# A change to a kernel

A Trainium2 kernel in raw Bass. Each change is traced through the code before it is run; then its result is given, and at the end why.

## The inputs

From the reference program:

~~~python
kernel_name = 'mk_vit_tower_cls_d1_tok_img1024_r4_28602a'
~~~

The reference program's inputs, by name, type and shape:

~~~text
x: float32 [8, 512, 256, 4]
cls_tok: float32 [1, 1, 256]
L0_tok_weight: float32 [256, 4]
L0_tok_weighted_sum: float32 [256, 256]
L0_attn_WQ: float32 [256, 256]
L0_attn_WK: float32 [256, 256]
L0_attn_WV: float32 [256, 256]
L0_attn_WO: float32 [256, 256]
L0_ffn_router_w: float32 [256, 8]
L0_ffn_router_b: float32 [8]
L0_ffn_w1: float32 [8, 256, 64]
L0_ffn_w2: float32 [8, 64, 1024]
L0_ffn_lin2_w: float32 [1024, 256]
L0_ffn_lin2_b: float32 [256]
~~~

## The kernel

This version passes the check below. Parts that the changes do not touch are left out, as marked.

~~~python
from contextlib import ExitStack
import concourse.bass as bass
from concourse import mybir
ALU = mybir.AluOpType
ACT = mybir.ActivationFunctionType
AX_X = mybir.AxisListType.X
F32 = mybir.dt.float32
BF16 = mybir.dt.bfloat16
P = 128
B, S, IN, DD = 8, 512, 256, 4
D, NH, DK = 256, 16, 16
NE, RK, F = 8, 64, 1024
NT = S // P
KX = IN * DD // P
HT = D // P
NC = NE * RK // P
NF = F // P
CHUNKS = 4 * NT
EPS = 1e-5
MASKED = -1e30
Q_PART = (0, 0, 1, 1, 0, 2)
K_PART = (0, 1, 0, 1, 2, 0)
STACK = DK * len(Q_PART)
MAX_UNITS = [(qt, h, n) for qt, n in ((0, 4), (1, 2), (2, 1), (3, 1)) for h in range(0, NH, n)]
EXP_UNITS = [[(j, 1) for j in range(4)], [(j, 1) for j in range(4)], [(0, 2), (2, 2)], [(0, 4)]]
N_EXP = 4 * sum(len(u) for u in EXP_UNITS)
S_CLS, S_W1, S_MAX = 0, 1, NT
S_MT = S_MAX + len(MAX_UNITS)
S_EXP = S_MT + 1
S_USES = S_EXP + N_EXP
MAX_FROM = 1
SLOTS = 3
CONSTS = 20
def tok_uses(t):
    return [("xt", t, 0), ("xt", t, 1), ("tok", t)]
UP_USES = [("zt1", 0), ("zt1", 1), ("qk", 0)]
def tail_uses(new, tiles):
    def filler(*uses):
        return list(uses) if new else []
# ... lines 40 to 59 left out
PRO_ORDER = (
# ... lines 61 to 64 left out
BODY_ORDER = W2_USES + attention_uses(True) + tail_uses(True, NT)
LAST_ORDER = W2_USES + attention_uses(False) + tail_uses(False, NT)
BODY_USES = len(BODY_ORDER)
assert BODY_USES % SLOTS == 0 and S_USES % SLOTS == 0
OFFSET = {"pro": {u: n for n, u in enumerate(PRO_ORDER)},
# ... lines 70 to 72 left out
def wait(eng, sem, value):
    if isinstance(value, int) and value <= 0:
        return
    eng.wait_ge(sem, value)
def first(b):
    return isinstance(b, int) and b == 0
def brought_up(nb):
    return ("pro", 0) if first(nb) else ("body", nb - 1)
def tail_of(b):
    if isinstance(b, int):
        return ("pro", 0) if b == 0 else ("body", b - 1) if b < B else ("last", B - 1)
    return ("body", b - 1)
def units_of(c):
    n = S_EXP + sum(len(EXP_UNITS[k % NT]) for k in range(c))
    return [(n + i, j, w) for i, (j, w) in enumerate(EXP_UNITS[c % NT])]
class Steps:
    def __init__(self, eng, sem):
        self.eng, self.sem, self.base, self.n = eng, sem, 0, 0
    def __call__(self, ins):
        self.n += 1
        ins.then_inc(self.sem, 1)
        self.eng.wait_ge(self.sem, self.base + self.n)
    def loop(self, turn, per):
        self.start = self.n
        self.base, self.n = self.start + turn * per, 0
    def end(self, turns, per):
        assert self.n == per, (self.n, per)
        self.base, self.n = 0, self.start + turns * per
def build(nc, x, cls_tok, weight, wsum, WQ, WK, WV, WO, rw, rb, w1, w2, lw, lb, out):
    ctx = ExitStack()
    with ctx:
        def sb(name, shape, dt=F32):
            return ctx.enter_context(nc.sbuf_tensor(name, shape, dt))
        def sem(name):
            return ctx.enter_context(nc.semaphore(name))
        bank = [ctx.enter_context(nc.psum_tensor(f"bank{i}", [P, 512], F32)) for i in range(8)]
        scratch = nc.dram_tensor("qk_parts", (3, 4 * P, S), BF16, kind="Internal").ap()
        ident = sb("ident", [P, P])
        identb = sb("identb", [P, P], BF16)
        maskq = sb("maskq", [P, P], BF16)
        maskk = sb("maskk", [P, P], BF16)
        spread4 = sb("spread4", [DD, P])
        headmask = sb("headmask", [P, HT, NH])
        lower = sb("lower", [P, NE, NE])
        minus_half = sb("minus_half", [P, NT])
        select = sb("select", [P, NH], BF16)
        w_sb = sb("w_sb", [P, HT, DD])
        wT = sb("wT", [DD, D])
        wtok = sb("wtok", [P, KX, D])
        wq = sb("wq", [P, HT, 2 * D])
        wv = sb("wv", [P, HT, D])
        wo = sb("wo", [P, HT, D])
        rw_sb = sb("rw_sb", [P, HT, NE])
        rb_sb = sb("rb_sb", [P, NE])
        w1_sb = sb("w1_sb", [P, HT, NE * RK])
        w2_sb = sb("w2_sb", [P, NC, F])
        lw_sb = sb("lw_sb", [P, NF, D])
        bias = sb("bias", [P, D])
        vcls = sb("vcls", [P, NH, DK + 1])
        kc = sb("kc", [P, HT])
        kblk = sb("kblk", [P, HT, NH])
        xin = sb("xin", [P, 2, IN * DD])
        xT = sb("xT", [P, 4, 4 * P])
        hn = sb("hn", [P, NT, D])
        hc = sb("hc", [P, NT, D])
        x1 = sb("x1", [P, NT, D])
# ... lines 139 to 144 left out
        veps = sb("veps", [P, NT])
        shift = sb("shift", [P, NT])
        rstd = sb("rstd", [P, NT])
        qT = sb("qT", [P, HT, S])
        parts = sb("parts", [P, 3, 4, S], BF16)
        qs = sb("qs", [P, NH, S], BF16)
        ks = sb("ks", [P, NH, S], BF16)
        va = sb("va", [P, NT, NH, 2 * DK])
        cs = sb("cs", [P, NT, NH])
        top = sb("top", [P, NT, NH])
        mhl = sb("mhl", [P, NT, 2 * NH], BF16)
        msum = sb("msum", [P, NT, NH])
        mT = sb("mT", [P, S], BF16)
        pcls = sb("pcls", [P, NT, NH])
        ocls = sb("ocls", [P, NT, NH, DK + 1])
        pt = sb("pt", [P, 2, 4, S])
        ot = sb("ot", [P, 2, S])
        num = sb("num", [P, NT, 4, DK + 1])
        rden = sb("rden", [P, NT, 4])
        at = sb("at", [P, NT, D])
        lgT = sb("lgT", [P, S])
        lg = sb("lg", [P, NT, NE])
        lmax = sb("lmax", [P, NT])
# ... lines 168 to 170 left out
        rank = sb("rank", [P, NT, NE])
        mw = sb("mw", [P, NT, NE])
        tm = sb("tm", [P, 2, NE * RK])
        tT = sb("tT", [P, NC, S])
        g = sb("g", [P, 3, S])
        wsT = g[:, 0, :].rearrange("p (a n) -> p a n", a=IN // P)
        ws_sb = g[:, 1, :].rearrange("p (a n) -> p a n", a=HT)
        spread = g[:, 2, :].rearrange("p (k n) -> p k n", k=4)
        wrep = ot[:, 0, 0:D]
        rest = tm
        s_full = [sem(f"s_full{i}") for i in range(SLOTS)]
        s_free = [sem(f"s_free{i}") for i in range(SLOTS)]
        d_full = [sem(f"d_full{i}") for i in range(SLOTS)]
        d_free = [sem(f"d_free{i}") for i in range(SLOTS)]
        tok_w, attn_w, cls_in, ffn_in, ffn_w, last_bias = (
            sem(n) for n in ("tok_w", "attn_w", "cls_in", "ffn_in", "ffn_w", "last_bias"))
# ... lines 187 to 189 left out
        identb_ready, stack_set, va_set = sem("identb_ready"), sem("stack_set"), sem("va_set")
# ... lines 191 to 201 left out
        pv_full, ot_ready = sem("pv_full"), sem("ot_ready")
        num_ready, at_ready = sem("num_ready"), sem("at_ready")
        x1b_ready = sem("x1b_ready")
        lexp = sem("lexp")
        g_used = sem("g_used")
        lin_full, out_ready, out_stored = sem("lin_full"), sem("out_ready"), sem("out_stored")
        def d_at(part, name, b):
            n = OFFSET[part][name]
            i, k = n % SLOTS, n // SLOTS
            return bank[5 + i], d_full[i], d_free[i], k if part == "pro" else b * (BODY_USES // SLOTS) + k
        def s_at(n, b):
            i, k = n % SLOTS, n // SLOTS
            if not first(b) or n >= S_MAX:
                k -= 1
            return bank[i], s_full[i], s_free[i], b * (S_USES // SLOTS) + k
        def written(eng, part, name, b):
            ps, full, free, k = d_at(part, name, b)
            eng.wait_ge(full, k + 1)
            return ps, free
        def taken(eng, part, name, b):
            ps, full, free, k = d_at(part, name, b)
            eng.wait_ge(free, k + 1)
        def scored(eng, n, b):
            ps, full, free, k = s_at(n, b)
            eng.wait_ge(full, k + 1)
            return ps, free
        def score_taken(eng, n, b):
            ps, full, free, k = s_at(n, b)
            eng.wait_ge(free, k + 1)
        def w1_at(part, t, b):
            if part == "pro" or t == NT - 1:
                return d_at(part, ("w1", t), b)
            return s_at(t, B) if part == "last" else s_at(S_W1 + t, b + 1)
        block = ctx.enter_context(nc.Block())
        @block.sync
        def _(sp):
            def load_x(b, t):
                if t >= 2:
                    written(sp, brought_up(b)[0], ("xt", t - 2, 1), brought_up(b)[1])
                elif not first(b):
                    written(sp, brought_up(b - 1)[0], ("xt", t + 2, 1), brought_up(b - 1)[1])
                sp.dma_start(xin[:, t % 2, :], x[b, t * P:(t + 1) * P, :]).then_inc(x_full[t % 2], 16)
            def stack(b):
                wait(sp, scr_r, 2 * len(Q_PART) * 16 * b)
                for p, ready in enumerate((first_ready, second_ready, third_ready)):
                    sp.wait_ge(ready, 4 * b + 4)
                    sp.dma_start(scratch[p].rearrange("(a r) t -> r a t", r=P), parts[:, p, :, :]).then_inc(scr_w, 16)
                if not first(b):
                    scored(sp, S_USES - 1, b - 1)
                sp.wait_ge(scr_w, 3 * 16 * b + 48)
                for j in range(len(Q_PART)):
                    rows = slice(DK * j, DK * j + DK)
                    q_part = scratch[Q_PART[j]][0:2 * P].rearrange("(h d) t -> d h t", d=DK)
                    k_part = scratch[K_PART[j]][2 * P:4 * P].rearrange("(h d) t -> d h t", d=DK)
                    sp.dma_start(qs[rows, :, :], q_part).then_inc(scr_r, 16)
                    sp.dma_start(ks[rows, :, :], k_part).then_inc(scr_r, 16)
            def store(b):
                sp.wait_ge(out_ready, 4 * b + 5)
                sp.dma_start(out[b, 1:, :].rearrange("(t p) d -> p t d", p=P), x1b[:, :, :]).then_inc(out_stored, 16)
            sp.dma_start(ws_sb[:, :, :], wsum.rearrange("(a p) i -> p a i", p=P)).then_inc(tok_w, 16)
            sp.dma_start(w_sb[:, :, :], weight.rearrange("(a p) d -> p a d", p=P)).then_inc(tok_w, 16)
            sp.dma_start(hc[:, 0, :], cls_tok[0].broadcast_to([P, D])).then_inc(cls_in, 16)
            load_x(0, 0)
            load_x(0, 1)
            sp.dma_start(wq[:, :, 0:D], WQ.rearrange("(k p) n -> p k n", p=P)).then_inc(attn_w, 16)
            sp.dma_start(wq[:, :, D:2 * D], WK.rearrange("(k p) n -> p k n", p=P)).then_inc(attn_w, 16)
            sp.dma_start(wv[:, :, :], WV.rearrange("(k p) n -> p k n", p=P)).then_inc(attn_w, 16)
            sp.dma_start(wo[:, :, :], WO.rearrange("(k p) n -> p k n", p=P)).then_inc(attn_w, 16)
            sp.dma_start(rw_sb[:, :, :], rw.rearrange("(k p) n -> p k n", p=P)).then_inc(ffn_in, 16)
            sp.dma_start(rb_sb[:, :], rb.rearrange("(a n) -> a n", a=1).broadcast_to([P, NE])).then_inc(ffn_in, 16)
            for k in range(HT):
                sp.dma_start(w1_sb[:, k, :].rearrange("p (e r) -> p e r", r=RK),
                             w1[:, k * P:(k + 1) * P, :].rearrange("e p r -> p e r")).then_inc(ffn_in, 16)
            sp.dma_start(bias[:, :], lb.rearrange("(a n) -> a n", a=1).broadcast_to([P, D])).then_inc(last_bias, 16)
            load_x(0, 2)
            load_x(0, 3)
            sp.dma_start(w2_sb[:, :, :], w2.rearrange("e r f -> (e r) f").rearrange("(c p) f -> p c f", p=P)).then_inc(ffn_w, 16)
            sp.dma_start(lw_sb[:, :, :], lw.rearrange("(c p) n -> p c n", p=P)).then_inc(ffn_w, 16)
            stack(0)
            def turn(b, new=True):
                if new:
                    load_x(b + 1, 0)
                    load_x(b + 1, 1)
                if first(b):
                    sp.wait_ge(out_ready, 1)
                    sp.dma_start(out[:, 0, :], x1b[0:B, 0, :]).then_inc(out_stored, 16)
                else:
                    store(b - 1)
                if new:
                    load_x(b + 1, 2)
                    load_x(b + 1, 3)
                    stack(b + 1)
# ... lines 294 to 297 left out
            store(B - 1)
            sp.wait_ge(out_stored, 16 * (B + 1))
        @block.gpsimd
        def _(pool):
            G = nc.gpsimd
# ... lines 303 to 337 left out
            def rsqrt(n, tiles):
                pool.wait_ge(var_ready, n + 1)
                G.tensor_tensor(rstd[:, 0:tiles], veps[:, 0:tiles], minus_half[:, 0:tiles], ALU.pow).then_inc(rstd_ready, 1)
# ... lines 341 to 369 left out
            def turn(part, b, new=True):
                cls_values(b)
                if new:
                    rsqrt(2 * b + 3, NT)
                    third_parts(b + 1, (0, 1))
                rsqrt(2 * b + 4 if new else 2 * b + 3, NT)
                if new:
                    third_parts(b + 1, (2, 3))
                add_bias(part, b, b + 1, NT)
# ... lines 379 to 383 left out
        def _(act):
            A = nc.scalar
            def copy(part, name, b, dst, src):
                ps, free = written(act, part, name, b)
                A.activation(dst, src(ps), ACT.Copy).then_inc(free, 1)
            def first_part(part, b, nb, i):
                if i == 0:
                    wait(act, scr_w, 48 * nb)
                ps, free = written(act, part, ("qk", i), b)
                if i < HT:
                    A.activation(qT[:, i, :], ps[:, :], ACT.Copy)
                A.activation(parts[:, 0, i, :], ps[:, :], ACT.Copy).then_inc(first_ready, 1)
            def second_part(part, b, i):
                taken(act, part, ("qk", i), b)
                A.activation(parts[:, 1, i, :], rest[:, i % 2, :], ACT.Copy).then_inc(second_ready, 1)
            def v_tiles(part, b, t):
                copy(part, ("v", t), b, va[:, t:t + 2, :, 0:DK], lambda ps: ps[:, :].rearrange("p (t h d) -> p t h d", t=2, d=DK))
            def tT_tile(part, b, t):
                copy(part, ("tt", t), b, tT[:, :, t * P:(t + 1) * P], lambda ps: ps[:, :].rearrange("p (c n) -> p c n", c=NC))
            def tail(part, b, nb, new, tiles):
                if new:
                    first_part(part, b, nb, 0)
                    first_part(part, b, nb, 1)
                    second_part(part, b, 0)
                    first_part(part, b, nb, 2)
                    second_part(part, b, 1)
                copy(part, ("att", 0), b, aT[:, 0, 0:tiles * P], lambda ps: ps[:, 0:tiles * P])
                if new:
                    second_part(part, b, 2)
                    first_part(part, b, nb, 3)
                    if part == "pro":
                        act.wait_ge(va_set, 1)
                    v_tiles(part, b, 0)
                    second_part(part, b, 3)
                if tiles == NT:
                    act.wait_ge(shift_ready, b + 1)
                    for t in (2, 3):
                        ins = A.activation(z[:, t, :], x1[:, t, :], ACT.Identity, scale=rstd[:, t:t + 1], bias=shift[:, t:t + 1])
                    ins.then_inc(z_late_ready, 1)
                if new:
                    v_tiles(part, b, 2)
                copy(part, ("zt2", 0), b, aT[:, 0, 0:tiles * P], lambda ps: ps[:, 0:tiles * P])
                copy(part, ("lt",), b, lgT[0:NE, 0:tiles * P], lambda ps: ps[0:NE, 0:tiles * P])
                taken(act, part, ("rt",), b)
                A.activation(lg[:, 0:tiles, :], lg[:, 0:tiles, :], ACT.Exp).then_inc(lexp, 1)
                for t in range(tiles):
                    tT_tile(part, b, t)
            def gelus(part, b, n):
                for f in range(NF):
                    if f < 3:
                        wait(act, lin_full, b)
                    else:
                        act.wait_ge(g_used, (NF - 1) * b + f - 2)
                    ps, free = written(act, part, ("w2", f), b)
                    A.activation(g[:, f % 3, 0:n], ps[:, 0:n], ACT.Gelu).then_inc(free, 1)
            def exps(b, c):
                q, kt = (c - 2) // NT, (c - 2) % NT
                if kt == NT - 1:
                    wait(act, pv_full, 4 * b + q + 1)
                else:
                    wait(act, pv_used, (CHUNKS - 4) * b + (NT - 1) * q + kt + 1)
                n = S - P * (c % NT)
                for u, j, w in units_of(c):
                    ps, free = scored(act, u, b)
                    A.activation(pt[:, c % 2, j:j + w, 0:n], ps[:, 0:w * n].rearrange("p (h n) -> p h n", h=w),
                                 ACT.Exp, scale=DK ** -0.5).then_inc(free, 1)
            def copy_h(b):
                part, turn_ = tail_of(b)
                taken(act, part, ("wo", 0 if first(b) else NT - 2), turn_)
                A.activation(hc[:, :, :], hn[:, :, :], ACT.Copy).then_inc(hc_ready, 1)
            def turn(part, b, n, new=True):
                copy_h(b)
                gelus(part, b, n)
                act.wait_ge(cs_ready, b + 1)
                wait(act, ocls_ready, b)
                A.activation(pcls[:, :, :], cs[:, :, :], ACT.Exp, scale=DK ** -0.5).then_inc(pcls_ready, 1)
                for c in range(CHUNKS):
                    exps(b, c)
                tail(part, b, b + 1, new, NT)
            for i in range(HT):
                copy("pro", ("ws", i), 0, wsT[:, i, :], lambda ps: ps[:, 0:D])
            copy("pro", ("wt",), 0, wT[:, :], lambda ps: ps[0:DD, 0:D])
            copy("pro", ("wrep",), 0, wrep, lambda ps: ps[:, 0:D])
            for ht in range(HT):
                copy("pro", ("czt", ht), 0, zT[:, ht, 0:P], lambda ps: ps[:, 0:P])
            copy("pro", ("ck",), 0, kc[:, :], lambda ps: ps[:, 0:HT * P].rearrange("p (a n) -> p a n", n=P)[:, :, 0])
            copy("pro", ("cv",), 0, vcls[:, :, 0:DK], lambda ps: ps[:, 0:D].rearrange("p (h d) -> p h d", d=DK))
            tail("pro", 0, 0, True, 1)
            turn("body", 0, P)
            with act.Fori(1, B - 1) as b:
                turn("body", b, S)
# ... lines 475 to 477 left out
        def _(dve):
            V = nc.vector
            step = Steps(dve, dve_step)
            def layer_norm(n, src, tiles, shared=False):
                even, odd = stats[:, 0:tiles, 0:3], stats[:, 0:tiles, 3:6]
                mean, dif, var = mv[:, 0, 0:tiles], mv[:, 1, 0:tiles], mv[:, 2, 0:tiles]
                V.tensor_tensor(mean, even[:, :, 1], odd[:, :, 1], ALU.add)
                V.tensor_tensor(dif, even[:, :, 1], odd[:, :, 1], ALU.subtract)
                step(V.tensor_tensor(var, even[:, :, 2], odd[:, :, 2], ALU.add))
                V.tensor_scalar(mean, mean, 0.5, None, ALU.mult)
                V.tensor_scalar(var, var, 1.0 / D, EPS, ALU.mult, ALU.add)
                step(V.scalar_tensor_tensor(out=dif, in0=dif, scalar=0.25, in1=dif, op0=ALU.mult, op1=ALU.mult))
                V.tensor_tensor(veps[:, 0:tiles], var, dif, ALU.add).then_inc(var_ready, 1)
                dve.wait_ge(rstd_ready, n + 1)
                if shared:
                    V.scalar_tensor_tensor(out=shift[:, :], in0=mean, scalar=-1.0, in1=rstd[:, :], op0=ALU.mult,
                                           op1=ALU.mult).then_inc(shift_ready, 1)
                for t in range(2 if shared else tiles):
                    ins = V.tensor_scalar(z[:, t, :], src[:, t, :], mv[:, 0, t:t + 1], rstd[:, t:t + 1], ALU.subtract, ALU.mult)
                ins.then_inc(z_ready, 1)
            def copy(part, name, b, dst, src):
                ps, free = written(dve, part, name, b)
                V.tensor_copy(dst, src(ps)).then_inc(free, 1)
            def take_x(part, b, t, half):
                copy(part, ("xt", t, half), b, xT[:, 2 * (t % 2) + half, :], lambda ps: ps[:, :])
            def take_h(part, b, t):
                if part != "pro" and t == 0:
                    dve.wait_ge(hc_ready, b + 1)
                copy(part, ("tok", t), b, hn[:, t, :], lambda ps: ps[:, 0:D])
                taken(dve, part, ("tok", t), b)
                step(V.bn_stats(stats[:, t, :], hn[:, t, :]))
            def split(part, b, nb, j):
                dve.wait_ge(first_ready, 4 * nb + j + 1)
                wait(dve, third_ready, 4 * nb + j - 1)
                ps, free = written(dve, part, ("qk", j), b)
                V.tensor_tensor(rest[:, j % 2, :], ps[:, :], parts[:, 0, j, :], ALU.subtract).then_inc(free, 1)
            def take_z(part, b):
                copy(part, ("zt1", 0), b, zT[:, 0, :], lambda ps: ps[:, :])
                copy(part, ("zt1", 1), b, zT[:, 1, :], lambda ps: ps[:, :])
            def take_group(b, q):
                dve.wait_ge(pv_full, 4 * b + q + 1)
                V.tensor_copy(ot[:, q % 2, :], bank[3 + q % 2][:, :]).then_inc(ot_ready, 1)
# ... lines 520 to 532 left out
            def router(part, b, j, tiles):
# ... lines 534 to 536 left out
                def over_experts(a):
                    return a[:, 0:tiles].rearrange("p (t a) -> p t a", a=1).broadcast_to([P, tiles, NE])
# ... lines 539 to 542 left out
                step(V.tensor_reduce(lmax[:, 0:tiles], own_lg, AX_X, ALU.max))
                V.tensor_tensor(own_lg, own_lg, over_experts(lmax), ALU.subtract).then_inc(free, 1)
                dve.wait_ge(lexp, j + 1)
                step(V.tensor_reduce(lsum[:, 0:tiles], own_lg, AX_X, ALU.add))
# ... lines 547 to 557 left out
                step(V.tensor_reduce(rank[:, 0:tiles, :], gt, AX_X, ALU.add))
                step(V.scalar_tensor_tensor(out=mw[:, 0:tiles, :], in0=rank[:, 0:tiles, :], scalar=2.0,
                                            in1=own_lg, op0=ALU.is_lt, op1=ALU.mult))
            def take_cls(nb):
                wait(dve, pcls_ready, nb)
                ps, free = scored(dve, S_CLS, nb)
                V.tensor_copy(cs[:, :, :], ps[:, 0:NT * NH].rearrange("p (t h) -> p t h", h=NH)).then_inc(free, 1)
            def tail(part, b, j, new, tiles):
                if tiles == NT:
                    take_group(b, 3)
                if new:
                    split(part, b, j, 0)
                    split(part, b, j, 1)
                if tiles == NT:
                    normalise(part, b, 3)
                if new:
                    split(part, b, j, 2)
                copy(part, ("att", 1), b, aT[:, 1, 0:tiles * P], lambda ps: ps[:, 0:tiles * P])
                if new:
                    split(part, b, j, 3)
                for t in range(0, tiles, 2):
                    w = min(2, tiles)
                    if part != "pro" and t == 0:
                        dve.wait_ge(hc_ready, b + 1)
                        dve.wait_ge(x1b_ready, b + 1)
                    ps, free = written(dve, part, ("wo", t), b)
                    V.tensor_tensor(x1[:, t:t + w, :], ps[:, 0:w * D].rearrange("p (t d) -> p t d", t=w), hc[:, t:t + w, :],
                                    ALU.add).then_inc(free, 1)
                    taken(dve, part, ("wo", t), b)
                    for i in range(t, t + w):
                        ins = V.bn_stats(stats[:, i, :], x1[:, i, :])
                    step(ins)
                n = {"pro": 2, "last": 2 * B + 1}[part] if part != "body" else 2 * b + 4
                layer_norm(n, x1, tiles, tiles == NT)
                copy(part, ("zt2", 1), b, aT[:, 1, 0:tiles * P], lambda ps: ps[:, 0:tiles * P])
                if new:
                    take_cls(j)
                    dve.wait_ge(third_ready, 4 * j + 4)
                router(part, b, j, tiles)
                for t in range(tiles):
                    if t >= 2:
                        written(dve, part, ("tt", t - 2), b)
                    ps, full, free, k = w1_at(part, t, b)
                    dve.wait_ge(full, k + 1)
                    V.tensor_tensor(tm[:, t % 2, :].rearrange("p (e r) -> p e r", r=RK), ps[:, :].rearrange("p (e r) -> p e r", r=RK),
                                    mw[:, t, :].rearrange("p (e a) -> p e a", a=1).broadcast_to([P, NE, RK]), ALU.mult).then_inc(free, 1)
            def finish(b, tiles):
                dve.wait_ge(lin_full, b + 1)
                dve.wait_ge(x1b_ready, b + 1)
                for t in range(tiles):
                    V.tensor_tensor(x1b[:, t, :], bank[3 + t // 2][:, D * (t % 2):D * (t % 2 + 1)], x1b[:, t, :], ALU.add).then_inc(out_ready, 1)
            def maxima(b):
                for i, (qt, h, w) in enumerate(MAX_UNITS):
                    n = P * (qt + 1)
                    ps, free = scored(dve, S_MAX + i, b)
                    V.tensor_reduce(top[:, qt, h:h + w], ps[:, 0:w * n].rearrange("p (h n) -> p h n", h=w), AX_X, ALU.max).then_inc(free, 1)
                for u in (S_CLS, S_MT - 3, S_MT - 2, S_MT - 1):
                    score_taken(dve, u, b)
                hi, lo = mhl[:, :, 0:NH], mhl[:, :, NH:2 * NH]
                step(V.tensor_tensor(top[:, :, :], top[:, :, :], cs[:, :, :], ALU.max))
                step(V.tensor_copy(hi, top[:, :, :]))
                V.tensor_tensor(lo, top[:, :, :], hi, ALU.subtract).then_inc(mhl_ready, 1)
                dve.wait_ge(mhl_ready, b + 1)
                step(V.tensor_tensor(msum[:, :, :], hi, lo, ALU.add))
                V.tensor_tensor(cs[:, :, :], cs[:, :, :], msum[:, :, :], ALU.subtract).then_inc(cs_ready, 1)
            def max_rows(b):
                ps, free = scored(dve, S_MT, b)
                V.tensor_copy(mT[STACK:P, :], ps[STACK:P, :]).then_inc(free, 1)
                score_taken(dve, S_MT, b)
            def spread_rows(q):
                V.tensor_copy(qs[STACK:P, 4 * q:4 * q + 4, :],
                              mT[STACK:P, :].rearrange("p (a t) -> p a t", a=1).broadcast_to([P - STACK, 4, S])).then_inc(qs_max, 1)
            def turn(part, b, tiles, new=True):
                maxima(b)
                max_rows(b)
                spread_rows(0)
                if new:
                    take_x(part, b, 0, 0)
                    take_x(part, b, 0, 1)
                spread_rows(1)
                finish(b, tiles)
                spread_rows(2)
                spread_rows(3)
                if new:
                    take_h(part, b, 0)
                    take_x(part, b, 1, 0)
                    take_x(part, b, 1, 1)
                for q in range(4):
                    if q:
                        take_group(b, q - 1)
                    if new and q + 1 < NT:
                        take_h(part, b, q + 1)
                    if new and q + 2 == NT:
                        layer_norm(2 * b + 3, hn, NT)
                    if new and q + 1 == NT:
                        take_z(part, b)
                    if q:
                        normalise(part, b, q - 1)
                    if new and q + 2 < NT:
                        take_x(part, b, q + 2, 0)
                        take_x(part, b, q + 2, 1)
                tail(part, b, b + 1, new, NT)
# ... lines 660 to 665 left out
            V.memset(va[:, :, :, DK:DK + 1], 1.0)
            V.memset(va[:, :, :, DK + 1:2 * DK], 0.0).then_inc(va_set, 1)
            V.memset(vcls[:, :, DK:DK + 1], 1.0).then_inc(vcls_ready, 1)
            V.tensor_copy(ks[STACK:P, :, :], select[STACK:P, :].rearrange("p (h a) -> p h a", a=1).broadcast_to([P - STACK, NH, S])).then_inc(stack_set, 1)
            taken(dve, "pro", ("wrep",), 0)
            for k in range(KX):
                ps, free = written(dve, "pro", ("wtok", k), 0)
                V.tensor_tensor(wtok[:, k, :], ps[:, 0:D], wrep, ALU.mult).then_inc(free, 1)
            taken(dve, "pro", ("ck",), 0)
            for ht in range(HT):
                ins = V.tensor_scalar(kblk[:, ht, :], headmask[:, ht, :], kc[:, ht:ht + 1], None, ALU.mult)
            ins.then_inc(kblk_ready, 1)
            taken(dve, "pro", ("cv",), 0)
            V.tensor_copy(at[:, 0, :].rearrange("p (h d) -> p h d", d=DK), vcls[:, :, 0:DK]).then_inc(vcls_ready, 1)
            for t in range(NT):
                take_x("pro", 0, t, 0)
                take_x("pro", 0, t, 1)
                take_h("pro", 0, t)
            layer_norm(1, hn, NT)
            take_z("pro", 0)
            tail("pro", 0, 0, True, 1)
            before = step.n
            turn("body", 0, 1)
            per = step.n - before
            with dve.Fori(1, B - 1) as b:
                step.loop(b - 1, per)
                turn("body", b, NT)
            step.end(B - 2, per)
            turn("last", B - 1, NT, False)
            finish(B, NT)
        @block.tensor
        def _(pe):
            T = nc.tensor
            def d_bank(part, name, b):
                ps, full, free, k = d_at(part, name, b)
                wait(pe, free, k)
                return ps, full
            def s_bank(n, b):
                ps, full, free, k = s_at(n, b)
                wait(pe, free, k)
                return ps, full
# ... lines 707 to 732 left out
            def project(part, name, b, lhs, rhs, width):
                ps, full = d_bank(part, name, b)
                for k in range(HT):
                    ins = T.matmul(ps[:, 0:width], lhs(k), rhs(k), start=(k == 0), stop=(k == HT - 1))
                ins.then_inc(full, 1)
# ... lines 738 to 743 left out
                def qk0():
                    both(part, "zt1", b)
                    qk_tile(part, b, 0)
                def after_norm():
                    pe.wait_ge(z_ready, 2 if part == "pro" else 2 * b + 4)
                    zt1(0)
                return [after_norm, lambda: zt1(1), qk0]
            def nothing():
                pass
            def qk_tile(part, b, j):
                project(part, ("qk", j), b, lambda k: wq[:, k, j * P:(j + 1) * P], lambda k: zT[:, k, :], S)
# ... lines 755 to 760 left out
            def both(part, name, b):
                taken(pe, part, (name, 0), b)
                taken(pe, part, (name, 1), b)
# ... lines 764 to 783 left out
            def tail(part, b, new, tiles):
                if tiles == NT:
                    values(b, CHUNKS - 1)
                if new:
                    qk_tile(part, b, 1)
                if tiles == NT:
                    back(part, b, 3)
                if new:
                    qk_tile(part, b, 2)
                if tiles == NT:
                    pe.wait_ge(at_ready, 4 * b + 4)
                else:
                    pe.wait_ge(vcls_ready, 2)
                transpose_tiles(part, "att", b, at, tiles)
                if new:
                    qk_tile(part, b, 3)
                both(part, "att", b)
                for t in range(0, tiles, 2):
                    pair(part, "wo", b, t, tiles, aT, wo)
                if new:
                    pair(part, "v", b, 0, NT, zT, wv)
                    pair(part, "v", b, 2, NT, zT, wv)
                pe.wait_ge(z_ready, 2 * b + 5 if part == "body" else {"pro": 3, "last": 2 * B + 2}[part])
                if tiles == NT:
                    pe.wait_ge(z_late_ready, b + 1)
                transpose_tiles(part, "zt2", b, z, tiles)
                if new:
                    cls_scores(0 if part == "pro" else b + 1, part, b)
                both(part, "zt2", b)
                if part == "pro":
                    pe.wait_ge(ffn_in, 64)
                ps, full = d_bank(part, ("lt",), b)
                for k in range(HT):
                    ins = T.matmul(ps[0:NE, 0:tiles * P], rw_sb[:, k, :], aT[:, k, 0:tiles * P], start=(k == 0), stop=(k == HT - 1))
                ins.then_inc(full, 1)
                w1_tile(part, b, 0)
                taken(pe, part, ("lt",), b)
                ps, full = d_bank(part, ("rt",), b)
                for t in range(tiles):
                    ins = T.transpose(ps[:, t * P:(t + 1) * P], lgT[:, t * P:(t + 1) * P], ident[:, :])
                ins.then_inc(full, 1)
                for t in range(1, tiles):
                    w1_tile(part, b, t)
                for t in range(tiles):
                    weighted(part, b, t)
            def ffn_mid(part, b, f, n, between=lambda: None):
                if f == 0:
                    for t in range(n // P):
                        taken(pe, tail_of(b)[0], ("tt", t), tail_of(b)[1])
                    if first(b):
                        pe.wait_ge(ffn_w, 32)
                ps, full = d_bank(part, ("w2", f), b)
                for c in range(NC):
                    ins = T.matmul(ps[:, 0:n], w2_sb[:, c, f * P:(f + 1) * P], tT[:, c, 0:n], start=(c == 0), stop=(c == NC - 1),
                                   skip_group_check=True)
                    if c < NC - 1:
                        between()
                ins.then_inc(full, 1)
                between()
            def ffn_out(part, b, f, n, between=lambda: None):
                taken(pe, part, ("w2", f), b)
                if f == 0:
                    wait(pe, ot_ready, 4 * b)
                for t in range(n // P):
                    ins = T.matmul(bank[3 + t // 2][:, D * (t % 2):D * (t % 2 + 1)], g[:, f % 3, t * P:(t + 1) * P], lw_sb[:, f, :],
                                   start=(f == 0 and t % 2 == 0), stop=(f == NF - 1), skip_group_check=True)
                    if t < n // P - 1:
                        between()
                ins.then_inc(g_used if f < NF - 1 else lin_full, 1)
                between()
            def cls_scores(nb, part, b):
                taken(pe, part, ("qk", 1), b)
                if first(nb):
                    pe.wait_ge(kblk_ready, 1)
                ps, full = s_bank(S_CLS, nb)
                for qt in range(NT):
                    for ht in range(HT):
                        ins = T.matmul(ps[:, qt * NH:(qt + 1) * NH], qT[:, ht, qt * P:(qt + 1) * P], kblk[:, ht, :],
                                       start=(ht == 0), stop=(ht == HT - 1))
                ins.then_inc(full, 1)
# ... lines 864 to 919 left out
            def turn(part, b, n, new=True):
                units = iter(range(len(MAX_UNITS)))
                def one_unit():
                    for i in units:
                        max_unit(b, i)
                        break
                for f in range(NF - 1):
                    between = one_unit if f >= MAX_FROM else nothing
                    ffn_mid(part, b, f, n, between)
                    if f:
                        ffn_out(part, b, f - 1, n, between)
                for i in units:
                    max_unit(b, i)
                ffn_mid(part, b, NF - 1, n)
                if new:
                    xt(part, b, 0, 0)
                    xt(part, b, 0, 1)
                turn_maxima(b)
                ffn_out(part, b, NF - 2, n)
                ffn_out(part, b, NF - 1, n)
                if new:
                    for i in range(4):
                        tok(part, b, 0, i)
                    xt(part, b, 1, 0)
                    xt(part, b, 1, 1)
                for q in range(4):
                    attend_group(part, b, q, new)
                tail(part, b, new, NT)
# ... lines 948 to 967 left out
            transpose_tiles("pro", "czt", 0, z, 1)
# ... lines 969 to 997 left out
INPUTS = ["x", "cls_tok", "L0_tok_weight", "L0_tok_weighted_sum", "L0_attn_WQ", "L0_attn_WK", "L0_attn_WV", "L0_attn_WO",
          "L0_ffn_router_w", "L0_ffn_router_b", "L0_ffn_w1", "L0_ffn_w2", "L0_ffn_lin2_w", "L0_ffn_lin2_b"]
def kernel(**inputs):
# ... lines 1001 to 1005 left out
    for name in INPUTS:
# ... lines 1007 to 1010 left out
        args.append(nc.dram_tensor("in_" + name, a.shape, mybir.dt.from_np(a.dtype), kind="ExternalInput").ap())
    args.append(nc.dram_tensor("out_h", (B, S + 1, D), F32, kind="ExternalOutput").ap())
# ... lines 1013 to 1016 left out
~~~

## The check

Each version is built for the chip and then run in the instruction-level simulator with its race detector on. The run must end, and the outputs must be finite and agree with the reference within bounds. A version can fail by a data race, a semaphore race, a deadlock, NaN or inf, wrong values, a read of memory that it has not written, or a refusal by the build. The simulator fills memory that was never written with NaN and refuses most reads of bytes that still belong to an earlier tile.

## Change 1, to the kernel above

~~~diff
--- before.py
+++ after.py
@@ -5,6 +5,7 @@
 ACT = mybir.ActivationFunctionType
 AX_X = mybir.AxisListType.X
 F32 = mybir.dt.float32
+F32R = mybir.dt.float32r
 BF16 = mybir.dt.bfloat16
 P = 128
 B, S, IN, DD = 8, 512, 256, 4
@@ -105,19 +106,23 @@
             return ctx.enter_context(nc.sbuf_tensor(name, shape, dt))
         def sem(name):
             return ctx.enter_context(nc.semaphore(name))
+        def overlay(*layouts):
+            out = []
+            for layout in layouts:
+                with ExitStack() as own:
+                    keep = ctx if layout is layouts[-1] else own
+                    out += [keep.enter_context(nc.sbuf_tensor(name, shape, dt)) for name, shape, dt in layout]
+            return out
         bank = [ctx.enter_context(nc.psum_tensor(f"bank{i}", [P, 512], F32)) for i in range(8)]
         scratch = nc.dram_tensor("qk_parts", (3, 4 * P, S), BF16, kind="Internal").ap()
         ident = sb("ident", [P, P])
         identb = sb("identb", [P, P], BF16)
         maskq = sb("maskq", [P, P], BF16)
         maskk = sb("maskk", [P, P], BF16)
-        spread4 = sb("spread4", [DD, P])
         headmask = sb("headmask", [P, HT, NH])
         lower = sb("lower", [P, NE, NE])
         minus_half = sb("minus_half", [P, NT])
         select = sb("select", [P, NH], BF16)
-        w_sb = sb("w_sb", [P, HT, DD])
-        wT = sb("wT", [DD, D])
         wtok = sb("wtok", [P, KX, D])
         wq = sb("wq", [P, HT, 2 * D])
         wv = sb("wv", [P, HT, D])
@@ -125,14 +130,14 @@
         rw_sb = sb("rw_sb", [P, HT, NE])
         rb_sb = sb("rb_sb", [P, NE])
         w1_sb = sb("w1_sb", [P, HT, NE * RK])
-        w2_sb = sb("w2_sb", [P, NC, F])
-        lw_sb = sb("lw_sb", [P, NF, D])
+        w2_hi, w2_lo = sb("w2_hi", [P, NC, F], F32R), sb("w2_lo", [P, NC, F], F32R)
+        lw_hi, lw_lo = sb("lw_hi", [P, NF, D], F32R), sb("lw_lo", [P, NF, D], F32R)
         bias = sb("bias", [P, D])
         vcls = sb("vcls", [P, NH, DK + 1])
         kc = sb("kc", [P, HT])
         kblk = sb("kblk", [P, HT, NH])
         xin = sb("xin", [P, 2, IN * DD])
-        xT = sb("xT", [P, 4, 4 * P])
+        xT, parts = overlay([("xT", [P, 4, 4 * P], F32)], [("parts", [P, 3, 4, S], BF16)])
         hn = sb("hn", [P, NT, D])
         hc = sb("hc", [P, NT, D])
         x1 = sb("x1", [P, NT, D])
@@ -145,10 +150,8 @@
         veps = sb("veps", [P, NT])
         shift = sb("shift", [P, NT])
         rstd = sb("rstd", [P, NT])
-        qT = sb("qT", [P, HT, S])
-        parts = sb("parts", [P, 3, 4, S], BF16)
-        qs = sb("qs", [P, NH, S], BF16)
-        ks = sb("ks", [P, NH, S], BF16)
+        w2_in, lw_in, qs, ks = overlay([("w2_in", [P, NC, F], F32), ("lw_in", [P, NF, D], F32)],
+                                       [("qs", [P, NH, S], BF16), ("ks", [P, NH, S], BF16)])
         va = sb("va", [P, NT, NH, 2 * DK])
         cs = sb("cs", [P, NT, NH])
         top = sb("top", [P, NT, NH])
@@ -157,11 +160,17 @@
         mT = sb("mT", [P, S], BF16)
         pcls = sb("pcls", [P, NT, NH])
         ocls = sb("ocls", [P, NT, NH, DK + 1])
-        pt = sb("pt", [P, 2, 4, S])
-        ot = sb("ot", [P, 2, S])
+        tT_hi, tT_lo, pt = overlay([("tT_hi", [P, NC, S], F32R), ("tT_lo", [P, NC, S], F32R)], [("pt", [P, 2, 4, S], F32)])
+        wsT, ws_sb, spread, wrep, spread4, w_sb, wT, g, g_hi, g_lo, ot, at, qT = overlay(
+            [("wsT", [P, IN // P, D], F32), ("ws_sb", [P, HT, IN], F32),
+             ("spread", [P, 4, P], F32),
+             ("wrep", [P, D], F32),
+             ("spread4", [DD, P], F32),
+             ("w_sb", [P, HT, DD], F32), ("wT", [DD, D], F32)],
+            [("g", [P, 2, S], F32), ("g_hi", [P, 2, S], F32R), ("g_lo", [P, 2, S], F32R)],
+            [("ot", [P, 2, S], F32), ("at", [P, NT, D], F32), ("qT", [P, HT, S], F32)])
         num = sb("num", [P, NT, 4, DK + 1])
         rden = sb("rden", [P, NT, 4])
-        at = sb("at", [P, NT, D])
         lgT = sb("lgT", [P, S])
         lg = sb("lg", [P, NT, NE])
         lmax = sb("lmax", [P, NT])
@@ -171,12 +180,6 @@
         rank = sb("rank", [P, NT, NE])
         mw = sb("mw", [P, NT, NE])
         tm = sb("tm", [P, 2, NE * RK])
-        tT = sb("tT", [P, NC, S])
-        g = sb("g", [P, 3, S])
-        wsT = g[:, 0, :].rearrange("p (a n) -> p a n", a=IN // P)
-        ws_sb = g[:, 1, :].rearrange("p (a n) -> p a n", a=HT)
-        spread = g[:, 2, :].rearrange("p (k n) -> p k n", k=4)
-        wrep = ot[:, 0, 0:D]
         rest = tm
         s_full = [sem(f"s_full{i}") for i in range(SLOTS)]
         s_free = [sem(f"s_free{i}") for i in range(SLOTS)]
@@ -202,6 +205,9 @@
         pv_full, ot_ready = sem("pv_full"), sem("ot_ready")
         num_ready, at_ready = sem("num_ready"), sem("at_ready")
         x1b_ready = sem("x1b_ready")
+        w2_hi_ready, lw_hi_ready, ffn_split = sem("w2_hi_ready"), sem("lw_hi_ready"), sem("ffn_split")
+        tT_hi_ready = sem("tT_hi_ready")
+        g_hi_ready, g_lo_ready = sem("g_hi_ready"), sem("g_lo_ready")
         lexp = sem("lexp")
         g_used = sem("g_used")
         lin_full, out_ready, out_stored = sem("lin_full"), sem("out_ready"), sem("out_stored")
@@ -246,7 +252,9 @@
                 for p, ready in enumerate((first_ready, second_ready, third_ready)):
                     sp.wait_ge(ready, 4 * b + 4)
                     sp.dma_start(scratch[p].rearrange("(a r) t -> r a t", r=P), parts[:, p, :, :]).then_inc(scr_w, 16)
-                if not first(b):
+                if first(b):
+                    sp.wait_ge(ffn_split, 1)
+                else:
                     scored(sp, S_USES - 1, b - 1)
                 sp.wait_ge(scr_w, 3 * 16 * b + 48)
                 for j in range(len(Q_PART)):
@@ -275,8 +283,8 @@
             sp.dma_start(bias[:, :], lb.rearrange("(a n) -> a n", a=1).broadcast_to([P, D])).then_inc(last_bias, 16)
             load_x(0, 2)
             load_x(0, 3)
-            sp.dma_start(w2_sb[:, :, :], w2.rearrange("e r f -> (e r) f").rearrange("(c p) f -> p c f", p=P)).then_inc(ffn_w, 16)
-            sp.dma_start(lw_sb[:, :, :], lw.rearrange("(c p) n -> p c n", p=P)).then_inc(ffn_w, 16)
+            sp.dma_start(w2_in[:, :, :], w2.rearrange("e r f -> (e r) f").rearrange("(c p) f -> p c f", p=P)).then_inc(ffn_w, 16)
+            sp.dma_start(lw_in[:, :, :], lw.rearrange("(c p) n -> p c n", p=P)).then_inc(ffn_w, 16)
             stack(0)
             def turn(b, new=True):
                 if new:
@@ -399,7 +407,9 @@
             def v_tiles(part, b, t):
                 copy(part, ("v", t), b, va[:, t:t + 2, :, 0:DK], lambda ps: ps[:, :].rearrange("p (t h d) -> p t h d", t=2, d=DK))
             def tT_tile(part, b, t):
-                copy(part, ("tt", t), b, tT[:, :, t * P:(t + 1) * P], lambda ps: ps[:, :].rearrange("p (c n) -> p c n", c=NC))
+                ps, free = written(act, part, ("tt", t), b)
+                A.activation(tT_hi[:, :, t * P:(t + 1) * P], ps[:, :].rearrange("p (c n) -> p c n", c=NC),
+                             ACT.Copy).then_inc(tT_hi_ready, 1)
             def tail(part, b, nb, new, tiles):
                 if new:
                     first_part(part, b, nb, 0)
@@ -430,12 +440,14 @@
                     tT_tile(part, b, t)
             def gelus(part, b, n):
                 for f in range(NF):
-                    if f < 3:
+                    if f < 2:
                         wait(act, lin_full, b)
                     else:
-                        act.wait_ge(g_used, (NF - 1) * b + f - 2)
+                        act.wait_ge(g_used, (NF - 1) * b + f - 1)
                     ps, free = written(act, part, ("w2", f), b)
-                    A.activation(g[:, f % 3, 0:n], ps[:, 0:n], ACT.Gelu).then_inc(free, 1)
+                    A.activation(g[:, f % 2, 0:n], ps[:, 0:n], ACT.Gelu).then_inc(free, 1)
+                    taken(act, part, ("w2", f), b)
+                    A.activation(g_hi[:, f % 2, 0:n], g[:, f % 2, 0:n], ACT.Copy).then_inc(g_hi_ready, 1)
             def exps(b, c):
                 q, kt = (c - 2) // NT, (c - 2) % NT
                 if kt == NT - 1:
@@ -463,11 +475,15 @@
             for i in range(HT):
                 copy("pro", ("ws", i), 0, wsT[:, i, :], lambda ps: ps[:, 0:D])
             copy("pro", ("wt",), 0, wT[:, :], lambda ps: ps[0:DD, 0:D])
-            copy("pro", ("wrep",), 0, wrep, lambda ps: ps[:, 0:D])
+            copy("pro", ("wrep",), 0, wrep[:, :], lambda ps: ps[:, 0:D])
             for ht in range(HT):
                 copy("pro", ("czt", ht), 0, zT[:, ht, 0:P], lambda ps: ps[:, 0:P])
             copy("pro", ("ck",), 0, kc[:, :], lambda ps: ps[:, 0:HT * P].rearrange("p (a n) -> p a n", n=P)[:, :, 0])
             copy("pro", ("cv",), 0, vcls[:, :, 0:DK], lambda ps: ps[:, 0:D].rearrange("p (h d) -> p h d", d=DK))
+            act.wait_ge(ffn_w, 32)
+            for c in range(NC):
+                A.activation(w2_hi[:, c, :], w2_in[:, c, :], ACT.Copy).then_inc(w2_hi_ready, 1)
+            A.activation(lw_hi[:, :, :], lw_in[:, :, :], ACT.Copy).then_inc(lw_hi_ready, 1)
             tail("pro", 0, 0, True, 1)
             turn("body", 0, P)
             with act.Fori(1, B - 1) as b:
@@ -558,6 +574,15 @@
                 step(V.tensor_reduce(rank[:, 0:tiles, :], gt, AX_X, ALU.add))
                 step(V.scalar_tensor_tensor(out=mw[:, 0:tiles, :], in0=rank[:, 0:tiles, :], scalar=2.0,
                                             in1=own_lg, op0=ALU.is_lt, op1=ALU.mult))
+            def tT_rest(part, b, j, t):
+                dve.wait_ge(tT_hi_ready, 1 if part == "pro" else 4 * j - 2 + t)
+                ps, free = written(dve, part, ("tt", t), b)
+                cols = slice(t * P, (t + 1) * P)
+                V.tensor_tensor(tT_lo[:, :, cols], ps[:, :].rearrange("p (c n) -> p c n", c=NC), tT_hi[:, :, cols].bitcast(F32),
+                                ALU.subtract).then_inc(free, 1)
+            def g_rest(b, f, n):
+                dve.wait_ge(g_hi_ready, NF * b + f + 1)
+                V.tensor_tensor(g_lo[:, f % 2, 0:n], g[:, f % 2, 0:n], g_hi[:, f % 2, 0:n].bitcast(F32), ALU.subtract).then_inc(g_lo_ready, 1)
             def take_cls(nb):
                 wait(dve, pcls_ready, nb)
                 ps, free = scored(dve, S_CLS, nb)
@@ -601,13 +626,19 @@
                     dve.wait_ge(full, k + 1)
                     V.tensor_tensor(tm[:, t % 2, :].rearrange("p (e r) -> p e r", r=RK), ps[:, :].rearrange("p (e r) -> p e r", r=RK),
                                     mw[:, t, :].rearrange("p (e a) -> p e a", a=1).broadcast_to([P, NE, RK]), ALU.mult).then_inc(free, 1)
+                    if t >= 2:
+                        tT_rest(part, b, j, t - 2)
+                for t in range(max(tiles - 2, 0), tiles):
+                    tT_rest(part, b, j, t)
             def finish(b, tiles):
                 dve.wait_ge(lin_full, b + 1)
                 dve.wait_ge(x1b_ready, b + 1)
                 for t in range(tiles):
                     V.tensor_tensor(x1b[:, t, :], bank[3 + t // 2][:, D * (t % 2):D * (t % 2 + 1)], x1b[:, t, :], ALU.add).then_inc(out_ready, 1)
-            def maxima(b):
+            def maxima(b, tiles):
                 for i, (qt, h, w) in enumerate(MAX_UNITS):
+                    if i % 8 == 0:
+                        g_rest(b, i // 8, tiles * P)
                     n = P * (qt + 1)
                     ps, free = scored(dve, S_MAX + i, b)
                     V.tensor_reduce(top[:, qt, h:h + w], ps[:, 0:w * n].rearrange("p (h n) -> p h n", h=w), AX_X, ALU.max).then_inc(free, 1)
@@ -620,6 +651,7 @@
                 dve.wait_ge(mhl_ready, b + 1)
                 step(V.tensor_tensor(msum[:, :, :], hi, lo, ALU.add))
                 V.tensor_tensor(cs[:, :, :], cs[:, :, :], msum[:, :, :], ALU.subtract).then_inc(cs_ready, 1)
+                g_rest(b, NF - 2, tiles * P)
             def max_rows(b):
                 ps, free = scored(dve, S_MT, b)
                 V.tensor_copy(mT[STACK:P, :], ps[STACK:P, :]).then_inc(free, 1)
@@ -628,9 +660,10 @@
                 V.tensor_copy(qs[STACK:P, 4 * q:4 * q + 4, :],
                               mT[STACK:P, :].rearrange("p (a t) -> p a t", a=1).broadcast_to([P - STACK, 4, S])).then_inc(qs_max, 1)
             def turn(part, b, tiles, new=True):
-                maxima(b)
+                maxima(b, tiles)
                 max_rows(b)
                 spread_rows(0)
+                g_rest(b, NF - 1, tiles * P)
                 if new:
                     take_x(part, b, 0, 0)
                     take_x(part, b, 0, 1)
@@ -666,11 +699,10 @@
             V.memset(va[:, :, :, DK:DK + 1], 1.0)
             V.memset(va[:, :, :, DK + 1:2 * DK], 0.0).then_inc(va_set, 1)
             V.memset(vcls[:, :, DK:DK + 1], 1.0).then_inc(vcls_ready, 1)
-            V.tensor_copy(ks[STACK:P, :, :], select[STACK:P, :].rearrange("p (h a) -> p h a", a=1).broadcast_to([P - STACK, NH, S])).then_inc(stack_set, 1)
             taken(dve, "pro", ("wrep",), 0)
             for k in range(KX):
                 ps, free = written(dve, "pro", ("wtok", k), 0)
-                V.tensor_tensor(wtok[:, k, :], ps[:, 0:D], wrep, ALU.mult).then_inc(free, 1)
+                V.tensor_tensor(wtok[:, k, :], ps[:, 0:D], wrep[:, :], ALU.mult).then_inc(free, 1)
             taken(dve, "pro", ("ck",), 0)
             for ht in range(HT):
                 ins = V.tensor_scalar(kblk[:, ht, :], headmask[:, ht, :], kc[:, ht:ht + 1], None, ALU.mult)
@@ -681,8 +713,14 @@
                 take_x("pro", 0, t, 0)
                 take_x("pro", 0, t, 1)
                 take_h("pro", 0, t)
+                dve.wait_ge(w2_hi_ready, t + 1)
+                V.tensor_tensor(w2_lo[:, t, :], w2_in[:, t, :], w2_hi[:, t, :].bitcast(F32), ALU.subtract)
             layer_norm(1, hn, NT)
             take_z("pro", 0)
+            dve.wait_ge(lw_hi_ready, 1)
+            V.tensor_tensor(lw_lo[:, :, :], lw_in[:, :, :], lw_hi[:, :, :].bitcast(F32), ALU.subtract).then_inc(ffn_split, 1)
+            dve.wait_ge(ffn_split, 1)
+            V.tensor_copy(ks[STACK:P, :, :], select[STACK:P, :].rearrange("p (h a) -> p h a", a=1).broadcast_to([P - STACK, NH, S])).then_inc(stack_set, 1)
             tail("pro", 0, 0, True, 1)
             before = step.n
             turn("body", 0, 1)
@@ -692,6 +730,8 @@
                 turn("body", b, NT)
             step.end(B - 2, per)
             turn("last", B - 1, NT, False)
+            for f in range(NF):
+                g_rest(B, f, S)
             finish(B, NT)
         @block.tensor
         def _(pe):
@@ -831,26 +871,29 @@
                     for t in range(n // P):
                         taken(pe, tail_of(b)[0], ("tt", t), tail_of(b)[1])
                     if first(b):
-                        pe.wait_ge(ffn_w, 32)
+                        pe.wait_ge(ffn_split, 1)
                 ps, full = d_bank(part, ("w2", f), b)
                 for c in range(NC):
-                    ins = T.matmul(ps[:, 0:n], w2_sb[:, c, f * P:(f + 1) * P], tT[:, c, 0:n], start=(c == 0), stop=(c == NC - 1),
-                                   skip_group_check=True)
+                    for p, (w, act) in enumerate(((w2_hi, tT_hi), (w2_hi, tT_lo), (w2_lo, tT_hi))):
+                        ins = T.matmul(ps[:, 0:n], w[:, c, f * P:(f + 1) * P], act[:, c, 0:n], start=(c == 0 and p == 0),
+                                       stop=(c == NC - 1 and p == 2), skip_group_check=True)
                     if c < NC - 1:
                         between()
                 ins.then_inc(full, 1)
                 between()
             def ffn_out(part, b, f, n, between=lambda: None):
-                taken(pe, part, ("w2", f), b)
+                pe.wait_ge(g_lo_ready, NF * b + f + 1)
                 if f == 0:
                     wait(pe, ot_ready, 4 * b)
                 for t in range(n // P):
-                    ins = T.matmul(bank[3 + t // 2][:, D * (t % 2):D * (t % 2 + 1)], g[:, f % 3, t * P:(t + 1) * P], lw_sb[:, f, :],
-                                   start=(f == 0 and t % 2 == 0), stop=(f == NF - 1), skip_group_check=True)
+                    for p, (act, w) in enumerate(((g_hi, lw_hi), (g_hi, lw_lo), (g_lo, lw_hi))):
+                        ins = T.matmul(bank[3 + t // 2][:, D * (t % 2):D * (t % 2 + 1)], act[:, f % 2, t * P:(t + 1) * P], w[:, f, :],
+                                       start=(f == 0 and t % 2 == 0 and p == 0), stop=(f == NF - 1 and p == 2), skip_group_check=True)
                     if t < n // P - 1:
                         between()
                 ins.then_inc(g_used if f < NF - 1 else lin_full, 1)
-                between()
+                for t in range(n // P - 1, NT):
+                    between()
             def cls_scores(nb, part, b):
                 taken(pe, part, ("qk", 1), b)
                 if first(nb):
~~~

### Trace

**1. The diff in order.**
- `F32R` and `overlay(...)` are added. Each layout but the last is allocated and released, and the last is kept.
- `w2_sb` and `lw_sb` become hi/lo pairs in F32R.
- Overlays are formed: `xT`/`parts`; `w2_in`,`lw_in`/`qs`,`ks`; `tT_hi`,`tT_lo`/`pt`; setup tensors/`g`,`g_hi`,`g_lo`/`ot`,`at`,`qT`.
- New semaphores: `w2_hi_ready`, `lw_hi_ready`, `ffn_split`, `tT_hi_ready`, `g_hi_ready`, `g_lo_ready`.
- Sync: weights land in `w2_in`,`lw_in`, and `stack(0)` waits on `ffn_split`.
- Scalar: `tT_tile` no longer frees its bank, `g` has two slots, `g_hi` is made, and the weight hi copies are added.
- Vector: `tT_rest`, `g_rest` and the weight lo parts are added, and the `ks` select copy moves later.
- Tensor: three matmuls replace one in `ffn_mid` and `ffn_out`, the `g_lo_ready` wait is new, and `ffn_out` calls `between` more often when n=P.

**2. Overlay sizes, bytes per partition.** Does an earlier layout stick out past the kept one?
- `xT` 8192 against `parts` 12288.
- `w2_in`+`lw_in` 16384+8192=24576 against `qs`+`ks` 32768.
- `tT_hi`+`tT_lo` 16384 against `pt` 16384.
- Setup: 2048+2048+2048+1024+512+32+1024=8736. The `g` trio is 12288, and `ot`,`at`,`qT` are 12288.

None sticks out.

**3. Total space.**
- Constants up to `select` take about 1712. `wtok` 8192, `wq`,`wv`,`wo` 8192, router 96, `w1_sb` 4096: 22288.
- Split weights 32768+16384: 71440. `bias`, `vcls`, `kc`, `kblk` 2248: 73688.
- `xin` 8192, `parts` 12288, `hn`,`hc`,`x1` 12288: 106456.
- The omitted declarations include `x1b`,`z`,`zT`,`aT`, judged by use 4096 each, plus small statistics: about 123030.
- `qs`,`ks` 32768, `va` 8192, small maxima 1024, `mT` 1024, `pcls` 256, `ocls` 4352: about 170650.
- `pt` 16384, union 12288, `num`,`rden` 1152, `lgT` 2048, router pieces about 2500, `tm` 4096: about 209.1 thousand.

The Trainium skill's SBUF page gives about 208 KiB usable, or 212992. The sum fits by under 5 KiB, with the omitted sizes estimated.

**4. Prologue cycle?** Vector stops after `take_h("pro",0,0)` at `w2_hi_ready` ≥ 1. Scalar needs `ffn_w` 32, and those DMAs follow `load_x(0,3)`, which waits for `("xt",1,1)`. The slots of `xt(1,0)` and `xt(1,1)` were last held by `xt(0,0)` and `xt(0,1)`, both already freed by `take_x` before the stop. `tok(0)` is full, since `take_h` passed it. Tensor therefore reaches `xt(1,1)` and the DMAs go out. The exact PRO_ORDER is left out. Scalar's own earlier copies (`ck`,`cv`) precede the x work. No cycle is shown.

**5. `w2_in`,`lw_in` under `qs`,`ks`.** Vector reads `w2_in` at t=0..3 behind `w2_hi_ready` 1..4, then `lw_in` behind `lw_hi_ready`, and increments `ffn_split` on that last read. Scalar's reads precede the increments Vector waited for. `stack(0)` has `sp.wait_ge(ffn_split, 1)` before its `qs`/`ks` DMAs, and the select copy follows `dve.wait_ge(ffn_split, 1)`. `ffn_mid` waits on the same semaphore before the hi/lo weights. Closed.

**6. `xT` under `parts`.** `xT` covers parts 0 and 1. In turn b, could `take_x` overwrite `parts` while the DMA to scratch still reads? `take_x` comes after `maxima(b)`. Those units need `qs`/`ks`, whose DMAs are issued after `sp.wait_ge(scr_w, 3*16*b+48)`. The full count means the transfers landed. The wait in `max_unit` on `scr_r` is left out, but reading `qs` requires it. The other way, `first_part` waits for `qk`, after the `tok` matmuls on Tensor, which complete in program order. Closed.

**7. `tT` under `pt`.** `tT_hi` is written after `tt` is full, later on Tensor than `values(b, CHUNKS-1)`. `exps(b,0)` writes `pt` after `gelus` saw `("w2",7)` full, so every `tT` reader is done.

**8. `g` trio under `ot`,`at`,`qT`.** The suspicious pair is `g_lo` and `qT`, at the same bytes.
- Vector's first `g_rest(b,0)` comes after `take_cls(b)`, which waits for the `cls_scores` that read `qT`.
- Scalar writes `qT` in the tail after `exps`, where c=5 waits `pv_full` 4b+1. Tensor issues that group after `ffn_out(7)`, the last reader of `g_lo`.
- `g_hi`/`at`: the gelu phase waits for `w2` 0, later than the `att` transposes. `at` is refilled after `pv_full`.
- `g`/`ot`: `take_group` waits `pv_full`, and `back(3)` precedes `w2` 0.
- Setup: `wrep`, `wsT`, `spread` are finished by the last `wtok`, before `at` tile 0 is written. `wT` ends before `qT`.

**9. The two-slot `g` ring.** Gelu f≥2 waits `7b+f-1`, meaning `ffn_out` 0..f-2 are done; f=2, b=3 gives 22 = 21+1. `ffn_out(f-2)` waited on `g_lo_ready`, so Vector's read is also finished. For f<2, `lin_full` ≥ b covers slots 6 and 7 of the previous turn. `g_rest` waits 8b+f+1, matching one `g_hi_ready` per gelu.

**10. Deadlock between maxima and the FFN?** There are 4+8+16+16=44 units. `g_rest` is placed at i=0,8,..,40 for f=0..5. Tensor issues four units in `ffn_mid(f)` and four in `ffn_out(f-1)`.
- f=1: units 0-3, then `ffn_out(0)` needs only `g_rest(0)`, before unit 0.
- f=2: units 8-11. Unit 11 needs unit 8 taken, behind `g_rest(1)`; `ffn_mid(1)` is already issued.
- f=6: units 40-43 behind `g_rest(5)`, then `ffn_out(5)`.

With n=P, `range(0, NT)` still makes four calls. `g_rest(6)` needs gelu 6, behind `ffn_out(4)`. `turn_maxima` comes before `ffn_out(6)`, and `mhl_ready` comes before `g_rest(6)`. `g_rest(7)` needs `ffn_out(5)`. Progress is possible throughout.

**11. `tt` banks.** The `tT_hi_ready` target is 1 for the prologue, then 4j-2+t: j=1 gives 2..5, j=8 gives 30..33, and 1+32=33 increments exist. Vector frees the bank after Scalar's read. `tt(3)` needs `tt(0)` freed, done at t=2 before `tm(3)`; `tt(2)` needs at most `w1(3)`, which needs `tt(1)`. No cycle appears.

**12. Operands and accumulation.** Both matmul operands are F32R, written by Scalar or Vector with that output dtype; lo comes from a bitcast read of hi, so hi·hi+hi·lo+lo·hi keeps the product accurate. `start` is set only at p=0, and on t%2==0 in `ffn_out`. The Trainium skill's PSUM page says this clears the bank's bits, so the odd tile's first matmul overwrites. After the last turn, `g_rest(B,f,S)` serves the closing FFN; its Tensor loop is left out.

**13. Weighing.** No fault follows from the printed lines. The riskiest new access is `g_lo` over `qT`, closed by `take_cls` one way and by `act.wait_ge(pv_full...)` the other. Remaining risk is the space estimate and the omitted Tensor and Pool lines. The forecast is a pass.

Verdict before the run: it passes the check (chance of passing: 82 in 100).

### Result

The version passed the check.

## Why change 1 passed

A near version deadlocked:

~~~text
DeadlockException: Deadlock detected!
simulate(): machine quiescent with 52 timeline(s) still parked — deadlock:
  core 0 I-1343: parked on SemWait { wait: SyncWait { sync_type: semaphore, id: 100, ant_name: Some("s_full0"), wait_mode: sem_ge_imm, wait_value: Some(6), wait_reg: None }, receive_overhead_ns: 7 }
  core 0 I-2752: parked on SemWait { wait: SyncWait { sync_type: semaphore, id: 154, ant_name: Some("g_lo_ready"), wait_mode: sem_ge_imm, wait_value: Some(3), wait_reg: None }, receive_overhead_ns: 29 }
[cut]
~~~

From that version to this one:

~~~diff
--- before.py
+++ after.py
@@ -893,5 +893,6 @@
                         between()
                 ins.then_inc(g_used if f < NF - 1 else lin_full, 1)
-                between()
+                for t in range(n // P - 1, NT):
+                    between()
             def cls_scores(nb, part, b):
                 taken(pe, part, ("qk", 1), b)
~~~

The likeliest place to break is the first body turn, where `n` is P. `maxima` runs `g_rest(b, i // 8, tiles * P)` before every eighth unit, while `ffn_out` f waits for `g_lo_ready` at `NF * b + f + 1`. So before `ffn_out(f-1)`, Tensor must have issued at least 8(f-1) units. The line `for t in range(n // P - 1, NT)` makes four calls when `n` is P. With four more from `ffn_mid(f)`, 8(f-1)+4 units are out in time.

The near version had a single `between()` there:
- f=1 issues units 0-3, then 4.
- f=2 issues 5-8, then 9.
- f=3 issues 10-13, and Tensor then waits in `ffn_out(2)` for `g_lo_ready` 3.

Vector makes that third increment only before unit 16, and it is stopped at unit 14. Unit 14 is score use 4+14=18, slot 0, with k=6-1=5, so it waits for `s_full0` at 6. Both values stand in the message. The engines are inferred from the code, since the message prints only ids.

The deciding rule comes from the code: each wait must be met by work issued before the other engine blocks on a signal that comes only after that wait. When `n` is S, both forms make four calls.

The trace in hindsight. The forecast was right. Step 10 decided it: it counted four calls even for n=P and matched `g_rest` to units 0, 8, ..., 40. Its 44 units and ranges recount correctly.

One phrase in step 8 is ambiguous: "`wT` ends before `qT`". Read as addresses it is false: packed as listed, `wT` spans 7712 to 8736 and `qT` starts at 8192. Read as time of use it can stand.

Steps 4, 6, 11 and 12 leaned partly on left-out lines, and step 3 on estimated sizes. The pass settles, for the build and simulator, the space doubt, the prologue order and the closing FFN. It settles nothing about the chip.

To carry over. When work interleaved through a callback also paces another engine's signals, count the callbacks for every trip length, the shortest first turn included. Check that the units issued before each wait cover those the signalling engine must consume first.
